# A change to a kernel

A Trainium2 kernel in raw Bass. Each change is traced through the code before it is run; then its result is given, and at the end why.

## The inputs

From the reference program:

~~~python
kernel_name = 'mk_flamingo_gated_d1_seqx_r4_45ca6b'
~~~

The reference program's inputs, by name, type and shape:

~~~text
x: float32 [4, 512, 512]
ctx_512: float32 [4, 64, 128]
g_xattn: float32 [1]
g_ffn: float32 [1]
L0_xattn_Wq: float32 [2048, 512]
L0_xattn_w_kc_q: float32 [16, 128, 384]
L0_xattn_w_kc_kv: float32 [16, 128, 128]
L0_xattn_W_qr: float32 [16, 384, 64]
L0_xattn_W_kr: float32 [16, 128, 64]
L0_xattn_Wo: float32 [512, 2048]
L0_ffn_wq_gate: int32 [1408, 512]
L0_ffn_s_gate: float32 [1408]
L0_ffn_wq_up: int32 [1408, 512]
L0_ffn_s_up: float32 [1408]
L0_ffn_wq_down: int32 [512, 1408]
L0_ffn_s_down: float32 [512]
~~~

## The kernel

This version passes the check below. Parts that the changes do not touch are left out, as marked.

~~~python
import concourse.bass as bass
from concourse import mybir
from contextlib import ExitStack
FP32 = mybir.dt.float32
FP16 = mybir.dt.float16
INT32 = mybir.dt.int32
ALU = mybir.AluOpType
ACT = mybir.ActivationFunctionType
AX = mybir.AxisListType
RMAX = bass.bass_isa.ReduceOp.max
P = 128
B, S, D = 4, 512, 512
H, L = 16, 64
DK = 128
DC = 128
CQ = 384
R = 64
HID = 1408
DCH = D // P
QCH = CQ // P
JCH = HID // P
TPB = S // P
NT = B * TPB
PAIRS = H // 2
BL = B * L
# ... lines 26 to 45 left out
def gated_block(nc, x_d, ctx_d, ctx_swapped_d, cos_d, sin_d, gx_d, gf_d, wq_d, wkcq_d, wkckv_d,
                wqr_d, wkr_d, wo_d, wffn_d, sg_d, su_d, sd_d, out_d):
    ctx = ExitStack()
    with ctx:
        def sb(name, shape, dt):
            return ctx.enter_context(nc.sbuf_tensor(name, shape, dt))
        def sem(name):
            return ctx.enter_context(nc.semaphore(name))
# ... lines 54 to 59 left out
        down_row = sb("down_row", [P, D], FP32)
# ... lines 61 to 102 left out
        wo = v32[:, H * D:2 * H * D].rearrange("p (h n) -> p h n", h=H)
        t2 = work[:, 0:H * BL]
        ex = [work[:, i * HL:(i + 1) * HL] for i in range(2)]
        x2t = work[:, 2048:4096].bitcast(FP16).rearrange("p (s c t) -> p s c t", s=2, c=DCH)
        u_t = work[:, 4096:8192]
        pt = work[:, 4096:6144].bitcast(FP16).rearrange("p (i s q t) -> p i s q t", i=2, s=2, q=PAIRS)
        xn = [work[:, 6144 + i * D:6144 + (i + 1) * D] for i in range(2)]
        xt = work[:, 7168:8192].bitcast(FP16).rearrange("p (i s c t) -> p i s c t", i=2, s=2, c=DCH)
        sil = [work[:, 4096 + i * S:4096 + (i + 1) * S] for i in range(2)]
        hid = [work[:, 5120 + i * S:5120 + (i + 1) * S] for i in range(2)]
        o_sb = [work[:, 6144 + i * D:6144 + (i + 1) * D] for i in range(TPB)]
        junk = g_region[:, 2 * at_end:2 * at_end + 4 * D]
        a1t = g32[:, at_end + 2 * D:at_end + 2 * D + PAIRS * DK].rearrange("p (q k) -> p q k", q=PAIRS)
        krt = spare[:, :].rearrange("p (q n) -> p q n", q=PAIRS)
        xn2 = [spare[:, i * D:(i + 1) * D] for i in range(TPB)]
        def w_hi(m, r):
            return g_region[:, bass.ds(r * B * HL + m * HL, piece_width(r))]
        def staged(r):
            return work[:, 2048 + r % 2 * PIECE:2048 + r % 2 * PIECE + piece_width(r)].bitcast(INT32)
        def staged_again(r):
            at_r = (PPW + r % 2) * B * HL
# ... lines 124 to 126 left out
        def columns(part, m, at_w, width):
            return part(m, at_w // PIECE)[:, at_w % PIECE:at_w % PIECE + width]
        at = PIECES * PIECE
        h_all = v_region[:, at:at + 2 * JCH * S].rearrange("p (s j t) -> p s j t", s=2, j=JCH)
        at += 2 * JCH * S
        w_tmp = v_region[:, at:at + 2 * PIECE].bitcast(FP32)
        def piece_source(m, r):
            return wffn_d[:, bass.ds(m, 1), r * PIECE:r * PIECE + piece_width(r)].rearrange("p a n -> p (a n)")
        psum = ctx.enter_context(nc.psum_tensor("psum", [P, 4096], FP32))
        def slot(n):
            return psum[:, ((n + 3) % 4) * 1024:((n + 3) % 4 + 1) * 1024]
        def scores_ps(i):
            return psum[:, (i % 2) * HL:(i % 2 + 1) * HL]
# ... lines 140 to 145 stand in the diff
            return psum[:, 1024 + (j % 2) * 512:1024 + (j % 2) * 512 + S]
        def bank(i):
            return psum[:, i * 512:(i + 1) * 512]
        def x2t_ps(i):
            return bank((4, 5, (JCH - 2) % 2, 2 + (JCH - 2) % 2)[i])
        def down_ps(i):
            return psum[:, 3072 + (i % 2) * 512:3072 + (i % 2) * 512 + D]
        names = ["g_up", "exp_scale", "v_up", "v_down", "tanh_x", "tanh_f",
                 "attn_gain", "t0", "t1", "h_bound", "h_up", "gate_k", "up_k", "down_k"]
        def s1(name):
            i = names.index(name)
            return sc[:, i:i + 1]
        w_scale = sc[:, 20:23]
        w_inv = sc[:, 23:26]
# ... lines 160 to 168 left out
        x_loaded = [None] + [sem(f"x_loaded{g}") for g in range(1, B)]
        params_loaded = sem("params_loaded")
        piece_loaded = [sem(f"piece_loaded{k}") for k in range(2)]
        out_stored = [sem(f"out_stored{k}") for k in range(TPB)]
# ... lines 173 to 208 left out
        xn_ready = sem("xn_ready")
        xt_filled = sem("xt_filled")
        xt_hi_ready = sem("xt_hi_ready")
# ... lines 212 to 236 left out
        xn2_ready = sem("xn2_ready")
# ... lines 238 to 242 left out
        silu_ready = sem("silu_ready")
        hidden_ready = sem("hidden_ready")
        h_hi_ready = sem("h_hi_ready")
        h_lo_ready = sem("h_lo_ready")
# ... lines 247 to 252 stand in the diff
        def slot_of(stage, n):
            return slot(order.index(f"{stage}{n}"))
        def v_part(s, v):
            return v_all[:, v // 2, s, v % 2 * 2:v % 2 * 2 + 2].rearrange("p b n -> p (b n)")
# ... lines 257 to 260 left out
        def x_tile(t):
            return x_res[:, bass.ds(t, 1), :].rearrange("p a n -> p (a n)")
        block = ctx.enter_context(nc.Block())
        @block.sync
        def _(sp):
            sp.dma_start(ctx_t, ctx_d).then_inc(ctx_loaded, 16)
            sp.dma_start(cos_t, cos_d).then_inc(ctx_loaded, 16)
            for q in range(2):
                half = slice(q * H * R // 2, (q + 1) * H * R // 2)
                sp.dma_start(wkr[:, half], wkr_d[:, half]).then_inc(wkr_loaded[q], 16)
            sp.dma_start(wkckv, wkckv_d).then_inc(wkckv_loaded, 16)
            def load_keys(g):
                sp.dma_start(wqr[:, 4 * g:4 * g + 4], wqr_d[:, 4 * g:4 * g + 4]).then_inc(keys_loaded[g], 16)
                sp.dma_start(wkcq[:, 4 * g:4 * g + 4], wkcq_d[:, 4 * g:4 * g + 4]).then_inc(keys_loaded[g], 16)
            load_keys(0)
            load_keys(1)
            for g, (h0, h1) in enumerate(WO_PARTS):
                sp.dma_start(wo[:, h0:h1], wo_d[:, h0:h1]).then_inc(wo_loaded[g], 16)
            load_keys(2)
            load_keys(3)
            sp.dma_start(gx[:, :], gx_d.partition_broadcast(P)).then_inc(params_loaded, 16)
            sp.dma_start(gf[:, :], gf_d.partition_broadcast(P)).then_inc(params_loaded, 16)
            sp.dma_start(sg[:, :], sg_d).then_inc(params_loaded, 16)
            sp.dma_start(su[:, :], su_d).then_inc(params_loaded, 16)
            sp.dma_start(down_row[:, :], sd_d.partition_broadcast(P)).then_inc(params_loaded, 16)
            for g in range(4):
                sp.dma_start(wq[:, 4 * g:4 * g + 4], wq_d[:, 4 * g:4 * g + 4]).then_inc(wq_loaded[g], 16)
            sp.wait_ge(g_scales_ready, 1)
            for t in range(TPB):
                sp.wait_ge(g_filled, t + 1)
                sp.dma_start(x_tile(t), x_d[:, t, :]).then_inc(first_x_loaded[t], 16)
            for g in range(1, B):
                sp.wait_ge(g_filled, 4 * g + 4)
                sp.dma_start(x_res[:, TPB * g:TPB * g + TPB], x_d[:, TPB * g:TPB * g + TPB]).then_inc(x_loaded[g], 16)
            def load_piece(m, r, wait=True):
                if wait:
                    sp.wait_ge(piece_cast, m * PPW + r - 1)
                    sp.wait_ge(piece_maxed, m * PPW + r - 1)
                sp.dma_start(staged(r), piece_source(m, r)).then_inc(piece_loaded[r % 2], 16)
            load_piece(0, 0, wait=False)
            load_piece(0, 1, wait=False)
            with sp.Fori(0, 2) as m:
# ... lines 303 to 308 left out
            sp.wait_ge(big_ready, 1)
            again = sp.value_load(big[0:1, 0:1], min_val=0, max_val=1)
            with sp.If(again != 0):
                for m in range(3):
                    for r in range(PPW):
                        n = m * PPW + r
# ... lines 315 to 327 stand in the diff
            nc.gpsimd.memset(less_zero[:, :], -ZERO_POINT).then_inc(pool_constants, 1)
            pool.wait_ge(pool_constants, 2)
            nc.gpsimd.affine_select(out=ident[:, :], in_=ident[:, :], compare_op=ALU.not_equal, fill=1.0,
# ... lines 331 to 335 left out
            def probabilities(i, m):
                pool.wait_ge(row_inv_ready, i + 1)
                nc.gpsimd.tensor_tensor(by_head(ex[m]), by_head(ex[m]),
                                        row_inv[:, m, :].unsqueeze(2).to_broadcast([P, H, L]), ALU.mult) \
                    .then_inc(probs_ready, 1)
            for n, inverted, ready in ((0, half_inv_ready, half_probs_ready), (1, row_inv_ready, probs_ready)):
                pool.wait_ge(inverted, 1)
                half = ex_half(n).rearrange("p (h l) -> p h l", h=H // 2)
                nc.gpsimd.tensor_tensor(half, half, row_inv[:, 0, n * H // 2:(n + 1) * H // 2].unsqueeze(2)
                                        .to_broadcast([P, H // 2, L]), ALU.mult).then_inc(ready, 1)
            for k in range(1, TPB):
                probabilities(k, k % 2)
            with pool.Fori(1, B) as g:
# ... lines 349 to 354 left out
            with pool.If(again != 0):
                pool.wait_ge(attn_ready, NT)
                pool.wait_ge(ffn_scales_ready, 1)
                pool.wait_ge(piece_cast, PIECES)
                for n in range(PIECES):
# ... lines 360 to 364 left out
                    nc.gpsimd.tensor_scalar(w_tmp[:, 0:w], staged_again(r), -ZERO_POINT, w_scale[:, m:m + 1],
                                            ALU.add, ALU.mult).then_inc(tmp_ready, 1)
                    pool.wait_ge(tmp_ready, n + 1)
                    nc.gpsimd.tensor_copy(w_hi(m, r), w_tmp[:, 0:w]).then_inc(piece_scaled, 1)
# ... lines 369 to 378 stand in the diff
            act.dma_start(sin_t, sin_d).then_inc(ctx_loaded, 16)
            squared = [0]
            def squares_of(w, loaded, parts, g):
                h0, h1 = parts[g]
# ... lines 383 to 385 left out
                nc.scalar.activation(junk[:, 0:(h1 - h0) * D], w[:, h0:h1, :].rearrange("p h n -> p (h n)"),
# ... lines 387 to 389 left out
            for k in range(2):
                act.wait_ge(kr_filled, k + 1)
                nc.scalar.activation(krt[:, 4 * k:4 * k + 4, :].rearrange("p q n -> p (q n)"), slot_of("kr", k),
                                     ACT.Copy).then_inc(kr_copied, 1)
            for k in range(4):
# ... lines 395 to 398 left out
                nc.scalar.activation(u_t[:, k * 1024:(k + 1) * 1024], slot_of("u", k), ACT.Copy) \
                    .then_inc(u_copied, 1)
            def copy_t2(k):
                act.wait_ge(t2_filled, k + 1)
                nc.scalar.activation(t2[:, k * 1024:(k + 1) * 1024], slot_of("t2_", k), ACT.Copy).then_inc(t2_copied, 1)
            def first_part_of_v(v):
                act.wait_ge(v_filled, v + 1)
                nc.scalar.activation(v_part(0, v), slot_of("v", v), ACT.Copy, scale=s1("v_up")).then_inc(v_hi_ready, 1)
# ... lines 407 to 421 left out
            act.wait_ge(params_loaded, 80)
            nc.scalar.activation(s1("tanh_x"), gx[:, :], ACT.Tanh).then_inc(tanh_ready, 1)
            nc.scalar.activation(s1("tanh_f"), gf[:, :], ACT.Tanh).then_inc(tanh_ready, 1)
# ... lines 425 to 430 stand in the diff
                nc.scalar.activation(g_all[:, 0, :, :, h * L:(h + 1) * L].rearrange("p c b l -> p (c b) l"),
                                     slot_of("g", h).rearrange("p (m l) -> p m l", l=L),
                                     ACT.Copy, scale=s1("g_up")).then_inc(g_hi_ready, 1)
                if h == H - 4:
                    act.wait_ge(ln_ready, 1)
# ... lines 436 to 449 stand in the diff
                    act.wait_ge(pt_filled, i)
                    nc.scalar.activation(pt[:, (k + 1) % 2, 0].rearrange("p q t -> p (q t)"), pt_ps, ACT.Copy,
                                         scale=P_SCALE).then_inc(pt_hi_ready, 1)
                if scores and (not isinstance(i, int) or i >= 2):
                    if k == 2 and ln_count is not None:
                        act.wait_ge(ln_ready, ln_count)
                    normalise(xn[k % 2], (i + 2) % NT).then_inc(xn_ready, 1)
                if scores:
                    if isinstance(i, int) and i == 0:
                        for n, shifted, ready in ((0, half_shifted_ready, half_exp_ready),
                                                  (1, shifted_ready, exp_ready)):
                            act.wait_ge(shifted, 1)
                            nc.scalar.activation(ex_half(n), ex_half(n), ACT.Exp, scale=s1("exp_scale")) \
                                .then_inc(ready, 1)
                    else:
                        act.wait_ge(shifted_ready, i + 1)
                        nc.scalar.activation(ex[k % 2], ex[k % 2], ACT.Exp, scale=s1("exp_scale")) \
                            .then_inc(exp_ready, 1)
# ... lines 468 to 473 left out
            for k in range(TPB):
                attention_period(k, k, True, k >= 1, 2)
            act.wait_ge(pool_constants, 2)
            with act.Fori(1, B - 1) as g:
                for k in range(TPB):
                    attention_period(g * TPB + k, k, True, True, g + 2)
                    cast_pieces(g - 1, k)
            for k in range(TPB):
                attention_period((B - 1) * TPB + k, k, True, True)
                cast_pieces(B - 2, k)
                normalise(xn2[k], k).then_inc(xn2_ready, 1)
            def first_parts_of_x2t(b, ps):
                for i in range(TPB):
                    act.wait_ge(x2t_filled, b * TPB + i + 1)
# ... lines 488 to 511 stand in the diff
            def by_batch(a):
                return a.rearrange("p (b l) -> p b l", b=B)
            nc.vector.tensor_tensor(by_batch(kvt[:, :]), by_batch(ctx_t),
                                    cos_t.unsqueeze(1).to_broadcast([P, B, L]), ALU.mult).then_inc(rope_step, 1)
            nc.vector.tensor_tensor(by_batch(ctx_s), by_batch(ctx_s),
                                    sin_t.unsqueeze(1).to_broadcast([P, B, L]), ALU.mult).then_inc(rope_step, 1)
            dve.wait_ge(rope_step, 2)
            nc.vector.tensor_tensor(kvt[:, :], kvt[:, :], ctx_s, ALU.add).then_inc(kv_ready, 1)
# ... lines 520 to 533 left out
            def sum_of_parts(k, k0, k1):
                dve.wait_ge(squares_ready, k1)
                nc.vector.tensor_reduce(tens_max[:, k:k + 1], part_sum[:, k0:k1], AX.X, ALU.add) \
                    .then_inc(tensor_max, 1)
            def fold_bound(first):
                step(nc.vector.tensor_scalar(s1("t0"), all_max[:, first:first + 1], all_max[:, first:first + 1],
                                             float(DK) ** 2, ALU.mult, ALU.mult))
            def fold_scales(first, up, ready):
                squares, t0, t1 = all_max[:, first + 1:first + 2], s1("t0"), s1("t1")
                step(nc.vector.tensor_scalar(t0, t0, squares, TINY, ALU.mult, ALU.max))
                step(nc.vector.tensor_scalar(t1.bitcast(INT32), t0.bitcast(INT32), 1, None, ALU.logical_shift_right))
                step(nc.vector.tensor_scalar(t1.bitcast(INT32), t1.bitcast(INT32), -1.0, float(0x5F3759DF),
                                             ALU.mult, ALU.add))
                nc.vector.tensor_scalar(s1(up), t1, 0.9 * TOP, None, ALU.mult).then_inc(ready, 1)
                dve.wait_ge(ready, 1)
# ... lines 549 to 599 left out
            step(nc.vector.tensor_tensor(s1("attn_gain"), s1("tanh_x"), s1("v_down"), ALU.mult))
            NEWTONS = 3
            LN_STEPS = 3 + 4 * NEWTONS + 1
            def normalisation(call, sets, scale, bias, stages=range(NEWTONS + 2)):
# ... lines 604 to 606 left out
                for stage in stages:
                    done = [0 if stage == 0 else 3 + 4 * (stage - 1)]
                    def after(instruction):
                        instruction.then_inc(ln_step, 1)
                        done[0] += 1
                        dve.wait_ge(ln_step, call * LN_STEPS + done[0])
                    if stage == 0:
                        after(nc.vector.tensor_scalar(v, var, EPS, None, ALU.add))
                        after(nc.vector.tensor_scalar(y.bitcast(INT32), v.bitcast(INT32), 1, None,
                                                      ALU.logical_shift_right))
                        after(nc.vector.tensor_scalar(y.bitcast(INT32), y.bitcast(INT32), -1.0, float(0x5F3759DF),
                                                      ALU.mult, ALU.add))
                    elif stage <= NEWTONS:
                        after(nc.vector.tensor_tensor(c, y, y, ALU.mult))
                        after(nc.vector.tensor_tensor(c, c, v, ALU.mult))
                        after(nc.vector.tensor_scalar(c, c, -0.5, 1.5, ALU.mult, ALU.add))
                        after(nc.vector.tensor_tensor(y, y, c, ALU.mult))
                    else:
                        after(nc.vector.tensor_scalar(scale, y, X_SCALE, None, ALU.mult))
                        nc.vector.scalar_tensor_tensor(out=bias, in0=mean, scalar=-1.0, in1=scale,
                                                       op0=ALU.mult, op1=ALU.mult).then_inc(ln_ready, 1)
            def of_batch(a, b):
                return a[:, bass.ds(b * TPB, TPB)].unsqueeze(1)
            def of_batches(a, b):
                return a[:, bass.ds(b * TPB, 3 * TPB)].rearrange("p (s t) -> p s t", s=3)[:, 0:3:2, :]
            def hold():
                dve.wait_ge(params_loaded, 80)
            def x_statistics(t, m, done, count):
                nc.vector.bn_stats(x_stats[:, m, :], x_tile(t)).then_inc(done, 1)
                hold()
                dve.wait_ge(done, count)
                nc.vector.bn_aggr(meanvar[:, 1, m, :], x_stats[:, m, :]).then_inc(meanvar_ready, 1)
            def first_normalisation(stages):
# ... lines 640 to 646 stand in the diff
                dve.wait_ge(g_hi_ready, h + 1)
                nc.vector.scalar_tensor_tensor(
                    out=g_all[:, 1, :, :, h * L:(h + 1) * L].rearrange("p c b l -> p (c b) l"),
                    in0=slot_of("g", h).rearrange("p (m l) -> p m l", l=L), scalar=s1("g_up"),
                    in1=g_all[:, 0, :, :, h * L:(h + 1) * L].rearrange("p c b l -> p (c b) l"),
                    op0=ALU.mult, op1=ALU.subtract).then_inc(g_lo_ready, 1)
# ... lines 653 to 664 left out
            def first_tile():
                hh = H // 2
                for n, scores, maxed, shifted in (
                        (0, half_scores_ready, half_max_ready, half_shifted_ready),
                        (1, scores_ready, row_max_ready, shifted_ready)):
                    half = scores_ps(0)[:, n * 512:(n + 1) * 512].rearrange("p (h l) -> p h l", h=hh)
                    rows = row_max[:, 0, n * hh:(n + 1) * hh]
                    dve.wait_ge(scores, 1)
                    nc.vector.tensor_reduce(rows, half, AX.X, ALU.max).then_inc(maxed, 1)
                    dve.wait_ge(maxed, 1)
                    nc.vector.tensor_tensor(ex_half(n).rearrange("p (h l) -> p h l", h=hh), half,
                                            rows.unsqueeze(2).to_broadcast([P, hh, L]), ALU.subtract) \
                        .then_inc(shifted, 1)
                for n, exped, summed, inverted in ((0, half_exp_ready, half_sum_ready, half_inv_ready),
                                                   (1, exp_ready, row_sum_ready, row_inv_ready)):
                    rows = slice(n * hh, (n + 1) * hh)
                    dve.wait_ge(exped, 1)
                    nc.vector.tensor_reduce(row_sum[:, 0, rows], ex_half(n).rearrange("p (h l) -> p h l", h=hh),
                                            AX.X, ALU.add).then_inc(summed, 1)
                    dve.wait_ge(summed, 1)
                    nc.vector.reciprocal(row_inv[:, 0, rows], row_sum[:, 0, rows]).then_inc(inverted, 1)
            def attention_period(i, k, scores, probs, attn):
                m = k % 2
                if scores:
                    second_part_of_rows(i + 1, k + 1)
                if scores and isinstance(i, int) and i == 0:
                    first_tile()
                    return
                if scores:
                    dve.wait_ge(scores_ready, i + 1)
                    nc.vector.tensor_reduce(row_max[:, m, :], by_head(scores_ps(k)), AX.X, ALU.max) \
                        .then_inc(row_max_ready, 1)
                    dve.wait_ge(row_max_ready, i + 1)
                    nc.vector.tensor_tensor(by_head(ex[m]), by_head(scores_ps(k)),
                                            row_max[:, m, :].unsqueeze(2).to_broadcast([P, H, L]),
                                            ALU.subtract).then_inc(shifted_ready, 1)
                if probs:
                    dve.wait_ge(pt_hi_ready, i)
                    nc.vector.scalar_tensor_tensor(out=pt[:, (k + 1) % 2, 1].rearrange("p q t -> p (q t)"),
                                                   in0=pt_ps, scalar=P_SCALE,
                                                   in1=pt[:, (k + 1) % 2, 0].rearrange("p q t -> p (q t)"),
                                                   op0=ALU.mult, op1=ALU.subtract).then_inc(pt_lo_ready, 1)
                if scores:
                    dve.wait_ge(exp_ready, i + 1)
                    nc.vector.tensor_reduce(row_sum[:, m, :], by_head(ex[m]), AX.X, ALU.add) \
                        .then_inc(row_sum_ready, 1)
                    dve.wait_ge(row_sum_ready, i + 1)
                    nc.vector.reciprocal(row_inv[:, m, :], row_sum[:, m, :]).then_inc(row_inv_ready, 1)
                if attn:
                    dve.wait_ge(attn_ready, i - 1)
                    nc.vector.scalar_tensor_tensor(out=x_tile(i - 2), in0=out_ps, scalar=s1("attn_gain"),
                                                   in1=x_tile(i - 2), op0=ALU.mult, op1=ALU.add) \
                        .then_inc(x1_ready, 1)
                    hold()
                    dve.wait_ge(x1_ready, i - 1)
                    nc.vector.bn_stats(x1_stats[:, (k + 2) % TPB, :], x_tile(i - 2)).then_inc(x1_stats_ready, 1)
                    hold()
                    dve.wait_ge(x1_stats_ready, i - 1)
                    nc.vector.bn_aggr(meanvar[:, 0, (k + 2) % TPB, :], x1_stats[:, (k + 2) % TPB, :]) \
                        .then_inc(x1_meanvar_ready, 1)
            def maxima_of_pieces(m, k):
                for r in PIECES_OF_PERIOD[k]:
                    dve.wait_ge(piece_loaded[r % 2], m * (16 * PPW // 2) + 16 * (r // 2 + 1))
                    nc.vector.tensor_reduce(ffn_max[:, bass.ds(m * PPW + r, 1)], staged(r), AX.X, ALU.max,
                                            apply_absolute_value=True).then_inc(piece_maxed, 1)
            def next_statistics(g, k):
                if k < 2:
                    for m in (2 * k, 2 * k + 1):
                        if isinstance(g, int):
# ... lines 734 to 736 left out
            for k in range(TPB):
                attention_period(k, k, True, k >= 1, k >= 2)
# ... lines 739 to 741 left out
                if k == 1:
                    dve.wait_ge(meanvar_ready, 2 * TPB)
                    normalisation(1, slice(1, 2), of_batch(ln_scale, 1), of_batch(ln_bias, 1))
            for g in range(2, B):
                dve.wait_ge(x_loaded[g], 16)
            with dve.Fori(1, B - 1) as g:
                for k in range(TPB):
                    attention_period(g * TPB + k, k, True, True, True)
                    next_statistics(g, k)
                    if k == 1:
                        dve.wait_ge(x1_meanvar_ready, g * TPB)
                        dve.wait_ge(meanvar_ready, g * TPB + 2 * TPB)
                        normalisation(g + 1, slice(0, 2), of_batches(ln_scale, g - 1), of_batches(ln_bias, g - 1))
                    maxima_of_pieces(g - 1, k)
            for k in range(TPB):
                attention_period((B - 1) * TPB + k, k, True, True, True)
                if k == 1:
                    dve.wait_ge(x1_meanvar_ready, (B - 1) * TPB)
                    normalisation(B, slice(0, 1), of_batch(ln_scale, B - 2), of_batch(ln_bias, B - 2))
                maxima_of_pieces(B - 2, k)
            def second_parts_of_x2t(b, ps):
                for i in range(TPB):
                    dve.wait_ge(x2t_hi_ready, b * TPB + i + 1)
                    nc.vector.tensor_tensor(x2t[:, 1, :, i * P:(i + 1) * P],
# ... lines 766 to 773 stand in the diff
            dve.wait_ge(piece_maxed, PIECES)
            nc.vector.tensor_reduce(tens_max[:, 4:7], ffn_max[:, :].rearrange("p (m n) -> p m n", m=3),
                                    AX.X, ALU.max).then_inc(tensor_max, 1)
# ... lines 777 to 780 left out
            step(nc.vector.tensor_scalar(w_bound, all_max[:, 4:7], ZERO_POINT, None, ALU.add))
            step(nc.vector.reciprocal(w_scale, w_bound))
            step(nc.vector.tensor_scalar(w_scale, w_scale, EXACT, 1.0, ALU.mult, ALU.subtract))
            step(nc.vector.tensor_tensor(w_scale, w_scale, w_big, ALU.mult))
            step(nc.vector.tensor_scalar(w_scale, w_scale, 1.0, None, ALU.add))
            step(nc.vector.reciprocal(w_inv, w_scale))
            step(nc.vector.tensor_tensor(s1("t0"), w_bound[:, 0:1], w_bound[:, 1:2], ALU.mult))
            step(nc.vector.tensor_tensor(s1("t0"), s1("t0"), all_max[:, 7:8], ALU.mult))
            step(nc.vector.tensor_scalar(s1("h_bound"), s1("t0"), float(D) * D, TINY, ALU.mult, ALU.max))
            step(nc.vector.reciprocal(s1("t1"), s1("h_bound")))
            step(nc.vector.tensor_scalar(s1("gate_k"), w_inv[:, 0:1], 1.0 / X_SCALE, None, ALU.mult))
            step(nc.vector.tensor_scalar(s1("up_k"), w_inv[:, 1:2], s1("t1"), TOP / X_SCALE, ALU.mult, ALU.mult))
            step(nc.vector.tensor_scalar(s1("down_k"), w_inv[:, 2:3], s1("h_bound"), 1.0 / TOP, ALU.mult, ALU.mult))
            step(nc.vector.tensor_tensor(s1("down_k"), s1("down_k"), s1("tanh_f"), ALU.mult))
            step(nc.vector.tensor_scalar(sg[:, :], sg[:, :], s1("gate_k"), None, ALU.mult))
            step(nc.vector.tensor_scalar(su[:, :], su[:, :], s1("up_k"), None, ALU.mult))
            nc.vector.tensor_scalar(down_row[:, :], down_row[:, :], s1("down_k"), None, ALU.mult) \
                .then_inc(ffn_scales_ready, 1)
            attention_period(NT + 1, 1, False, False, True)
            dve.wait_ge(x1_meanvar_ready, NT)
            normalisation(B + 1, slice(0, 1), of_batch(ln_scale, B - 1), of_batch(ln_bias, B - 1))
# ... lines 802 to 808 stand in the diff
                    nc.vector.scalar_tensor_tensor(out=hid[j % 2], in0=up_ps(j), scalar=su[:, j:j + 1],
                                                   in1=sil[j % 2], op0=ALU.mult, op1=ALU.mult) \
                        .then_inc(hidden_ready, 1)
# ... lines 812 to 822 stand in the diff
            for _ in range(WARM_UPS):
                nc.tensor.transpose(pt_ps[:, 0:P], ident[:, :], ident[:, :])
            pe.wait_ge(kv_ready, 1)
            for q in range(PAIRS):
                if q % 4 == 0:
                    pe.wait_ge(wkr_loaded[q // 4], 16)
                last = nc.tensor.matmul(slot_of("kr", q // 4)[:, q % 4 * BL:(q % 4 + 1) * BL], wkr[:, q * P:(q + 1) * P], kvt[:, :],
                                        start=True, stop=True)
                if q % 4 == 3:
                    last.then_inc(kr_filled, 1)
            def make_u(k):
                for h in range(4 * k, 4 * k + 4):
                    last = nc.tensor.matmul(slot_of("u", k)[:, (h % 4) * BL:(h % 4 + 1) * BL],
                                            wkckv[:, h * DK:(h + 1) * DK], kvt[:, :], start=True, stop=True)
                last.then_inc(u_filled, 1)
            def make_a1(k):
                for q in range(4 * k, 4 * k + 4):
                    if q % 2 == 0:
                        pe.wait_ge(keys_loaded[q // 2], 32)
                    for c in range(QCH):
                        for h in (2 * q, 2 * q + 1):
                            half = (h % 2) * R
                            last = nc.tensor.matmul(slot_of("a1_", k)[half:half + R, q % 4 * DK:(q % 4 + 1) * DK],
                                                    wqr[:, h, c, :], wkcq[:, h, c, :],
                                                    start=c == 0, stop=c == QCH - 1)
                last.then_inc(a1_filled, 1)
            def make_t2(k):
                for h in range(4 * k, 4 * k + 4):
                    half = (h % 2) * R
                    at_h = (t2_at(h) % 4) * BL
                    last = nc.tensor.matmul(slot_of("t2_", k)[:, at_h:at_h + BL], a1t[half:half + R, h // 2, :],
                                            krt[half:half + R, h // 2, :], start=True, stop=True)
                last.then_inc(t2_filled, 1)
            def make_v(v):
# ... lines 857 to 859 left out
                for m in range(2):
                    b = v % 2 * 2 + m
                    for h in (2 * q, 2 * q + 1):
                        half = (h % 2) * L
                        at_u = h * BL + b * L
                        last = nc.tensor.matmul(slot_of("v", v)[half:half + L, m * D:(m + 1) * D],
                                                u_t[:, at_u:at_u + L], wo[:, h, :], start=True, stop=True)
                last.then_inc(v_filled, 1)
# ... lines 868 to 904 left out
            def transpose_rows(dst, src):
                for c in range(DCH):
                    last = nc.tensor.transpose(dst[:, c * P:(c + 1) * P], src[:, c * P:(c + 1) * P], ident[:, :])
# ... lines 908 to 916 stand in the diff
                    pe.wait_ge(v_lo_ready, 2 * PAIRS - 3 + h)
                else:
                    pe.wait_ge(g_lo_ready, h - 3)
                for c in range(DCH):
                    last = nc.tensor.matmul(slot_of("g", h)[:, c * BL:(c + 1) * BL], wq[:, h, c * P:(c + 1) * P],
                                            t2[:, t2_at(h) * BL:(t2_at(h) + 1) * BL], start=True, stop=True)
                last.then_inc(g_filled, 1)
            def g_at(s, c, b, n):
                return g_region[:, bass.ds((s * DCH + c) * B * HL + b * HL + n * 512, 512)]
            def v_at(q, s, b):
                return v_region[:, bass.ds((q * 2 + s) * B * D + b * D, D)]
# ... lines 928 to 936 stand in the diff
                        pe.wait_ge(g_lo_ready, H - 2)
                        for n in range(HL // 512):
                            if n == 1:
                                last.then_inc(half_scores_ready, 1)
                                pe.wait_ge(g_lo_ready, H)
                            for c in range(DCH):
                                for sx, sy in ((0, 0), (0, 1), (1, 0)):
                                    last = nc.tensor.matmul(scores_ps(k)[:, n * 512:(n + 1) * 512],
                                                            xt[:, m, sx, c, :], g_at(sy, c, b, n),
                                                            start=c == 0 and sx + sy == 0,
                                                            stop=c == DCH - 1 and sx == 1)
                    else:
                        for c in range(DCH):
                            for sx, sy in ((0, 0), (0, 1), (1, 0)):
                                for n in range(HL // 512):
                                    last = nc.tensor.matmul(scores_ps(k)[:, n * 512:(n + 1) * 512],
                                                            xt[:, m, sx, c, :], g_at(sy, c, b, n),
                                                            start=c == 0 and sx + sy == 0,
                                                            stop=c == DCH - 1 and sx == 1)
                    last.then_inc(scores_ready, 1)
                if probs:
                    if isinstance(i, int) and i == 1:
                        pe.wait_ge(half_probs_ready, 1)
                    pe.wait_ge(probs_ready, i)
                    if not isinstance(i, int) or i >= 2:
                        pe.wait_ge(pt_lo_ready, i - 1)
                    for q in range(PAIRS):
                        last = nc.tensor.transpose(pt_ps[:, q * P:(q + 1) * P],
                                                   ex[(k + 1) % 2][:, q * P:(q + 1) * P], ident[:, :])
                    last.then_inc(pt_filled, 1)
                if attn:
                    pe.wait_ge(pt_lo_ready, i - 1)
                    if not isinstance(i, int) or i >= 3:
                        pe.wait_ge(x1_ready, i - 2)
                    bb = b if k % TPB >= 2 else b - 1
                    for q in range(PAIRS):
                        for sx, sy in ((0, 0), (0, 1), (1, 0)):
                            last = nc.tensor.matmul(out_ps, pt[:, k % 2, sx, q, :], v_at(q, sy, bb),
                                                    start=q == 0 and sx + sy == 0,
                                                    stop=q == PAIRS - 1 and sx == 1)
                    last.then_inc(attn_ready, 1)
            for k in range(TPB):
                attention_period(k, k, 0, True, k >= 1, k >= 2)
            with pe.Fori(1, B) as g:
                for k in range(TPB):
                    attention_period(g * TPB + k, k, g, True, True, True)
            def transpose_batch(b, ps):
                for i in range(TPB):
# ... lines 985 to 991 stand in the diff
                                                     (1, up_ps(j), up_filled, hidden_ready)):
                            if j >= 2:
# ... lines 994 to 1019 stand in the diff
            attention_period(NT + 1, 1, B, False, False, True)
            pe.wait_ge(pt_lo_ready, NT)
            pe.wait_ge(xt_lo_ready, NT + 1)
            pe.wait_ge(piece_cast, PIECES)
# ... lines 1024 to 1030 left out
def kernel(x, ctx_512, g_xattn, g_ffn, L0_xattn_Wq, L0_xattn_w_kc_q, L0_xattn_w_kc_kv, L0_xattn_W_qr,
# ... lines 1032 to 1046 left out
    laid = [
        ("x", a["x"].reshape(NT, P, D).transpose(1, 0, 2)),
# ... lines 1049 to 1054 left out
        ("wq", a["wq"].reshape(H, DK, D).transpose(1, 0, 2)),
# ... lines 1056 to 1059 left out
        ("wo", a["wo"].T.reshape(H, DK, D).transpose(1, 0, 2)),
        ("wffn", np.stack([a["wg"].T.reshape(DCH, P, HID).transpose(1, 0, 2).reshape(P, W_COLS),
# ... lines 1062 to 1078 left out
~~~

## The check

Each version is built for the chip and then run in the instruction-level simulator with its race detector on. The run must end, and the outputs must be finite and agree with the reference within bounds. A version can fail by a data race, a semaphore race, a deadlock, NaN or inf, wrong values, a read of memory that it has not written, or a refusal by the build. The simulator fills memory that was never written with NaN and refuses most reads of bytes that still belong to an earlier tile. The race detector takes semaphore waits and drains, with what follows from them, as order. Queue order serves between TensorE's matmuls and transposes, except in the row-tile case below; on another engine it does not order a compute instruction's write after an earlier compute instruction's read, whatever the distance. It also counts as data races, when nothing orders them, two engines on one PSUM bank and 32-partition quadrant, reads included; two matmuls from different row tiles of one tiling mode into one bank and quadrant; and two Pool instructions in which different Q7 cores both read or both write the same 16 partitions, the cores being counted from each operand's start partition. A wait on an engine's compute instruction covers its earlier compute instructions. Most reads of SBUF or PSUM bytes last written under another tensor's name are refused, padding included.

## Change 1, to the kernel above

~~~diff
--- before.py
+++ after.py
@@ -140,6 +140,8 @@
         pt_ps = psum[:, 2048:3072]
         out_ps = psum[:, 3072:3584]
         xt_ps = psum[:, 3584:4096]
+        def rows_ps(t):
+            return out_ps if isinstance(t, int) and t == 1 else xt_ps
         def gate_ps(j):
             return psum[:, (j % 2) * 512:(j % 2) * 512 + S]
         def up_ps(j):
@@ -247,6 +249,9 @@
         down_filled = sem("down_filled")
         down_scaled = sem("down_scaled")
         out_ready = sem("out_ready")
+        half_down_filled = sem("half_down_filled")
+        half_down_scaled = sem("half_down_scaled")
+        half_out_ready = sem("half_out_ready")
         order = ["kr0", "kr1", "u0", "u1", "u2", "a1_0", "u3", "t2_0", "t2_1"]
         order += [f"v{v}" for v in range(PAIRS - 1)] + ["a1_1", f"v{PAIRS - 1}", "t2_2", "t2_3"]
         order += [f"v{v}" for v in range(PAIRS, 2 * PAIRS)] + [f"g{h}" for h in range(H)]
@@ -315,13 +320,21 @@
                         if n >= 2:
                             sp.wait_ge(piece_split, n - 1)
                         sp.dma_start(staged_again(r), piece_source(m, r)).then_inc(piece_loaded[r % 2], 16)
-            with sp.Fori(0, B) as b:
+            def store(b, i):
+                sp.wait_ge(out_ready, b * TPB + i + 1)
+                sp.dma_start(out_d[:, bass.ds(b * TPB + i, 1), :], o_sb[i].rearrange("p (a n) -> p a n", a=1)) \
+                    .then_inc(out_stored[i], 16)
+            with sp.Fori(0, B - 1) as b:
                 for i in range(TPB):
-                    sp.wait_ge(out_ready, b * TPB + i + 1)
-                    sp.dma_start(out_d[:, bass.ds(b * TPB + i, 1), :], o_sb[i].rearrange("p (a n) -> p a n", a=1)) \
-                        .then_inc(out_stored[i], 16)
+                    store(b, i)
+            for i in range(TPB - 1):
+                store(B - 1, i)
+            for ready, count, n in ((half_out_ready, 1, 0), (out_ready, NT, 1)):
+                half = slice(n * D // 2, (n + 1) * D // 2)
+                sp.wait_ge(ready, count)
+                sp.dma_start(out_d[:, NT - 1, half], o_sb[TPB - 1][:, half]).then_inc(out_stored[TPB - 1], 16)
             for i in range(TPB):
-                sp.wait_ge(out_stored[i], 16 * (B + 1))
+                sp.wait_ge(out_stored[i], 16 * (B + 1 + (i == TPB - 1)))
         @block.gpsimd
         def _(pool):
             nc.gpsimd.memset(ident[:, :], 0.0).then_inc(pool_constants, 1)
@@ -369,10 +382,6 @@
                     pool.wait_ge(piece_scaled, n + 1)
                     nc.gpsimd.tensor_tensor(w_lo(m, r), w_tmp[:, 0:w], w_hi(m, r), ALU.subtract) \
                         .then_inc(piece_split, 1)
-            with pool.Fori(0, B) as b:
-                for i in range(TPB):
-                    pool.wait_ge(down_scaled, b * TPB + i + 1)
-                    nc.gpsimd.tensor_tensor(o_sb[i], o_sb[i], x_tile(b * TPB + i), ALU.add).then_inc(out_ready, 1)
         @block.scalar
         def _(act):
             act.dma_start(ctx_s, ctx_swapped_d).then_inc(ctx_loaded, 16)
@@ -425,6 +434,10 @@
             def normalise(dst, t):
                 return nc.scalar.activation(dst, x_tile(t), ACT.Identity, scale=ln_scale[:, bass.ds(t, 1)],
                                             bias=ln_bias[:, bass.ds(t, 1)])
+            def first_part_of_rows(t, k):
+                act.wait_ge(xt_filled, t + 1)
+                nc.scalar.activation(xt[:, k % 2, 0].rearrange("p c t -> p (c t)"), rows_ps(t), ACT.Copy) \
+                    .then_inc(xt_hi_ready, 1)
             act.wait_ge(g_scales_ready, 1)
             for h in range(H):
                 act.wait_ge(g_filled, h + 1)
@@ -436,14 +449,10 @@
                     for t in range(2):
                         normalise(xn[t], t).then_inc(xn_ready, 1)
                 if h == H - 2:
-                    act.wait_ge(xt_filled, 1)
-                    nc.scalar.activation(xt[:, 0, 0].rearrange("p c t -> p (c t)"), xt_ps, ACT.Copy) \
-                        .then_inc(xt_hi_ready, 1)
+                    first_part_of_rows(0, 0)
             def attention_period(i, k, scores, probs, ln_count=None):
                 if scores:
-                    act.wait_ge(xt_filled, i + 2)
-                    nc.scalar.activation(xt[:, (k + 1) % 2, 0].rearrange("p c t -> p (c t)"), xt_ps, ACT.Copy) \
-                        .then_inc(xt_hi_ready, 1)
+                    first_part_of_rows(i + 1, k + 1)
                     if isinstance(i, int) and i < 2:
                         normalise(xn[k % 2], i + 2).then_inc(xn_ready, 1)
                 if probs:
@@ -488,24 +497,28 @@
                     nc.scalar.activation(x2t[:, 0, :, i * P:(i + 1) * P],
                                          ps(i).rearrange("p (c t) -> p c t", c=DCH), ACT.Copy) \
                         .then_inc(x2t_hi_ready, 1)
+            attention_period(NT, 0, False, True)
             act.wait_ge(piece_cast, PIECES)
             act.wait_ge(piece_maxed, PIECES)
             first_parts_of_x2t(0, bank)
-            attention_period(NT, 0, False, True)
             act.wait_ge(ffn_scales_ready, 1)
-            with act.Fori(0, B) as b:
+            def batch(b, last):
                 for j in range(JCH):
                     act.wait_ge(gate_filled, b * JCH + j + 1)
                     nc.scalar.activation(sil[j % 2], gate_ps(j), ACT.Silu, scale=sg[:, j:j + 1]) \
                         .then_inc(silu_ready, 1)
                     act.wait_ge(hidden_ready, b * JCH + j + 1)
                     nc.scalar.activation(h_all[:, 0, j, :], hid[j % 2], ACT.Copy).then_inc(h_hi_ready, 1)
-                    if j in (1, 3, 5, 7):
+                    if j in (1, 3, 5, 7) and not last:
                         if j == 1:
                             act.wait_ge(ln_ready, B + 2)
                         i = j // 2
-                        normalise(xn2[i], (b * TPB + TPB + i) % NT).then_inc(xn2_ready, 1)
-                first_parts_of_x2t(b + 1, x2t_ps)
+                        normalise(xn2[i], b * TPB + TPB + i).then_inc(xn2_ready, 1)
+                if not last:
+                    first_parts_of_x2t(b + 1, x2t_ps)
+            with act.Fori(0, B - 1) as b:
+                batch(b, False)
+            batch(B - 1, True)
         @block.vector
         def _(dve):
             dve.wait_ge(ctx_loaded, 64)
@@ -640,7 +653,7 @@
                 normalisation(0, slice(1, 2), of_batch(ln_scale, 0), of_batch(ln_bias, 0), stages)
             def second_part_of_rows(i, k):
                 dve.wait_ge(xt_hi_ready, i + 1)
-                nc.vector.tensor_tensor(xt[:, k % 2, 1].rearrange("p c t -> p (c t)"), xt_ps,
+                nc.vector.tensor_tensor(xt[:, k % 2, 1].rearrange("p c t -> p (c t)"), rows_ps(i),
                                         xt[:, k % 2, 0].rearrange("p c t -> p (c t)"),
                                         ALU.subtract).then_inc(xt_lo_ready, 1)
             for h in range(H):
@@ -766,8 +779,9 @@
                                             ps(i).rearrange("p (c t) -> p c t", c=DCH),
                                             x2t[:, 0, :, i * P:(i + 1) * P], ALU.subtract) \
                         .then_inc(x2t_lo_ready, 1)
+            attention_period(NT, 0, False, True, False)
             second_parts_of_x2t(0, bank)
-            attention_period(NT, 0, False, True, True)
+            attention_period(NT, 0, False, False, True)
             step(nc.vector.tensor_tensor(sgsu[:, :], sg[:, :], su[:, :], ALU.mult))
             nc.vector.tensor_reduce(tens_max[:, 7:8], sgsu[:, :], AX.X, ALU.max,
                                     apply_absolute_value=True).then_inc(tensor_max, 1)
@@ -802,7 +816,7 @@
             for i in range(TPB):
                 dve.sem_inc(out_stored[i], 16)
             dve.wait_ge(ffn_scales_ready, 1)
-            with dve.Fori(0, B) as b:
+            def batch(b, last):
                 for j in range(JCH):
                     dve.wait_ge(up_filled, b * JCH + j + 1)
                     dve.wait_ge(silu_ready, b * JCH + j + 1)
@@ -812,11 +826,29 @@
                     dve.wait_ge(h_hi_ready, b * JCH + j + 1)
                     nc.vector.tensor_tensor(h_all[:, 1, j, :], hid[j % 2], h_all[:, 0, j, :], ALU.subtract) \
                         .then_inc(h_lo_ready, 1)
-                second_parts_of_x2t(b + 1, x2t_ps)
-                for i in range(TPB):
+                if not last:
+                    second_parts_of_x2t(b + 1, x2t_ps)
+                for i in range(TPB - last):
                     dve.wait_ge(down_filled, b * TPB + i + 1)
                     dve.wait_ge(out_stored[i], 16 * (b + 1))
                     nc.vector.tensor_tensor(o_sb[i], down_ps(i), down_row[:, :], ALU.mult).then_inc(down_scaled, 1)
+                    dve.wait_ge(down_scaled, b * TPB + i + 1)
+                    nc.vector.tensor_tensor(o_sb[i], o_sb[i], x_tile(b * TPB + i), ALU.add).then_inc(out_ready, 1)
+            with dve.Fori(0, B - 1) as b:
+                batch(b, False)
+            batch(B - 1, True)
+            i = TPB - 1
+            dve.wait_ge(out_stored[i], 16 * B)
+            for filled, scaled, ready, n in ((half_down_filled, half_down_scaled, half_out_ready, 0),
+                                             (down_filled, down_scaled, out_ready, 1)):
+                half = slice(n * D // 2, (n + 1) * D // 2)
+                count = NT if n else 1
+                dve.wait_ge(filled, count)
+                nc.vector.tensor_tensor(o_sb[i][:, half], down_ps(i)[:, half], down_row[:, half], ALU.mult) \
+                    .then_inc(scaled, 1)
+                dve.wait_ge(scaled, count)
+                nc.vector.tensor_tensor(o_sb[i][:, half], o_sb[i][:, half], x_tile(NT - 1)[:, half], ALU.add) \
+                    .then_inc(ready, 1)
         @block.tensor
         def _(pe):
             pe.wait_ge(ident_ready, 1)
@@ -908,9 +940,10 @@
                 return last
             for h in range(H):
                 if h == H - 1:
-                    pe.wait_ge(xn_ready, 1)
+                    pe.wait_ge(xn_ready, 2)
                     pe.wait_ge(g_lo_ready, H - 3)
-                    transpose_rows(xt_ps, xn[0]).then_inc(xt_filled, 1)
+                    for t in range(2):
+                        transpose_rows(rows_ps(t), xn[t]).then_inc(xt_filled, 1)
                 if h % 4 == 0:
                     pe.wait_ge(wq_loaded[h // 4], 16)
                 if h < 4:
@@ -928,9 +961,11 @@
             def attention_period(i, k, b, scores, probs, attn):
                 if scores:
                     m = k % 2
-                    pe.wait_ge(xn_ready, i + 2)
+                    if not (isinstance(i, int) and i == 0):
+                        pe.wait_ge(xn_ready, i + 2)
                     pe.wait_ge(xt_lo_ready, i + 1)
-                    transpose_rows(xt_ps, xn[(k + 1) % 2]).then_inc(xt_filled, 1)
+                    if not (isinstance(i, int) and i == 0):
+                        transpose_rows(xt_ps, xn[(k + 1) % 2]).then_inc(xt_filled, 1)
                     if not isinstance(i, int) or i >= 2:
                         pe.wait_ge(shifted_ready, i - 1)
                     if isinstance(i, int) and i == 0:
@@ -985,7 +1020,7 @@
                     pe.wait_ge(xn2_ready, b * TPB + i + 1)
                     transpose_rows(ps(i), xn2[i]).then_inc(x2t_filled, 1)
             def feed_forward(parts):
-                with pe.Fori(0, B) as b:
+                def batch(b, last):
                     pe.wait_ge(x2t_lo_ready, b * TPB + TPB)
                     for j in range(JCH):
                         for m, ps, filled, freed in ((0, gate_ps(j), gate_filled, silu_ready),
@@ -994,26 +1029,34 @@
                                 pe.wait_ge(freed, b * JCH + j - 1)
                             for c in range(DCH):
                                 for sx, w in parts:
-                                    last = nc.tensor.matmul(ps, columns(w, m, c * HID + j * P, P), x2t[:, sx, c, :],
+                                    done = nc.tensor.matmul(ps, columns(w, m, c * HID + j * P, P), x2t[:, sx, c, :],
                                                             start=c == 0 and (sx, w) == parts[0],
                                                             stop=c == DCH - 1 and (sx, w) == parts[-1])
-                            last.then_inc(filled, 1)
-                    pe.wait_ge(silu_ready, b * JCH + JCH - 1)
-                    pe.wait_ge(hidden_ready, b * JCH + JCH - 1)
-                    transpose_batch(b + 1, x2t_ps)
+                            done.then_inc(filled, 1)
+                    if not last:
+                        pe.wait_ge(silu_ready, b * JCH + JCH - 1)
+                        pe.wait_ge(hidden_ready, b * JCH + JCH - 1)
+                        transpose_batch(b + 1, x2t_ps)
                     pe.wait_ge(h_lo_ready, b * JCH + JCH - 1)
                     for i in range(TPB):
                         if i >= 2:
                             pe.wait_ge(down_scaled, b * TPB + i - 1)
-                        for j in range(JCH):
-                            if i == 0 and j == JCH - 1:
-                                pe.wait_ge(h_lo_ready, b * JCH + JCH)
-                            for sx, w in parts:
-                                last = nc.tensor.matmul(down_ps(i), h_all[:, sx, j, i * P:(i + 1) * P],
-                                                        columns(w, 2, j * D, D),
-                                                        start=j == 0 and (sx, w) == parts[0],
-                                                        stop=j == JCH - 1 and (sx, w) == parts[-1])
-                        last.then_inc(down_filled, 1)
+                        halves = 2 if last and i == TPB - 1 else 1
+                        for n in range(halves):
+                            width = D // halves
+                            for j in range(JCH):
+                                if i == 0 and j == JCH - 1:
+                                    pe.wait_ge(h_lo_ready, b * JCH + JCH)
+                                for sx, w in parts:
+                                    done = nc.tensor.matmul(down_ps(i)[:, n * width:(n + 1) * width],
+                                                            h_all[:, sx, j, i * P:(i + 1) * P],
+                                                            columns(w, 2, j * D + n * width, width),
+                                                            start=j == 0 and (sx, w) == parts[0],
+                                                            stop=j == JCH - 1 and (sx, w) == parts[-1])
+                            done.then_inc(down_filled if n == halves - 1 else half_down_filled, 1)
+                with pe.Fori(0, B - 1) as b:
+                    batch(b, False)
+                batch(B - 1, True)
             pe.wait_ge(shifted_ready, NT)
             transpose_batch(0, bank)
             attention_period(NT, 0, B, False, True, True)
~~~

### Trace

1. The hunks, in order.
- `rows_ps(t)`: tile 1 goes to `out_ps` (columns 3072:3584, bank 6), all other tiles to `xt_ps` (bank 7).
- Three new semaphores: `half_down_filled`, `half_down_scaled`, `half_out_ready`.
- SP: the last batch is peeled, tile 15 is stored in two halves, and the final wait on `out_stored[3]` is 16 higher.
- Pool: the residual add loop is removed.
- ACT: helper `first_part_of_rows`, reading `rows_ps(t)`.
- ACT: `attention_period(NT, ...)` moves ahead of `first_parts_of_x2t(0, bank)`; the last batch drops the `xn2` normalise and the `x2t` copy.
- DVE: `second_part_of_rows` reads `rows_ps(i)`.
- DVE: period NT is split into probs, `second_parts_of_x2t`, attn.
- DVE: the residual add moves here; tile 15 is scaled and added in halves of `down_ps(3)`.
- PE: tiles 0 and 1 are both transposed at `h == H - 1`; period 0 loses its transpose.
- PE: the last batch is peeled; the down matmul of tile 15 is split into two halves.

2. Is bank 6 free when PE transposes tile 1 into it at h = 15? `order` has 9 + 7 + 4 + 8 = 28 names before `g0`, so `g{h}` has index 28 + h and `slot` gives (31 + h) % 4. g13 takes slot 0, g14 slot 1, g15 slot 2, and g12 takes 43 % 4 = 3, columns 3072:4096, banks 6 and 7. PE waits `g_lo_ready >= H - 3` = 13, which is the DVE read of g12. That read follows `dve.wait_ge(g_hi_ready, h + 1)`, so the ACT read is covered too. No later g stage uses slot 3, so bank 6 is free.

3. Can `pe.wait_ge(xn_ready, 2)` be met? ACT normalises tiles 0 and 1 at `h == H - 4`, after `g_filled` 13 and `ln_ready` 1. PE has issued g0 to g14 by then, so no cycle passes through PE. `xt_filled` goes to 1 and then 2, both from PE, and period i ≥ 1 brings it to i + 2, the value ACT waits for.

4. Do readers of tiles 0 and 1 collide? ACT reads bank 7 at `xt_filled` 1 while PE may still write bank 6: separate banks. In period 0 ACT reads bank 6 after `xt_filled` 2, and DVE reads it after `xt_hi_ready` 2. The next PE write to `out_ps` is the attn matmul of period 2, behind `pe.wait_ge(xt_lo_ready, i + 1)` with i = 1, value 2. The transpose of period 1 into bank 7 needs only `xt_lo_ready` 1 and has 2. ACT rewrites `xn[0]` in period 0 after `xt_filled` 2, which covers both transposes. Inside `Fori`, `i` is no int and `xt_ps` is chosen on all three engines. These accesses are ordered.

5. Does the reordering at period NT = 16 deadlock? PE runs `transpose_batch(0, bank)` and then period 16. The transposes need `xn2_ready` 1 to 4, given by ACT in the loop before. The probs part of PE needs `probs_ready` 16 and `pt_lo_ready` 15, then raises `pt_filled` to 16. ACT copies `pt` and then `x2t`; DVE waits `pt_hi_ready` 16, then `x2t_hi_ready`, then `attn_ready` 15. PE's attn part needs `pt_lo_ready` 15 and `x1_ready` 14, both from period 15. No cycle forms. `bank(0..3)` and `pt_ps` (banks 4, 5) are disjoint. DVE writes `x2t[:, 1]` after `x2t_hi_ready`, which follows ACT's waits on `piece_cast` and `piece_maxed`, so the `staged` bytes are released.

6. Counts of the peeled batch. For b = 0, 1, 2 `xn2_ready`, `x2t_filled` and `x2t_lo_ready` reach 8, 12, 16; batch 3 waits `x2t_lo_ready >= 3 * 4 + 4` = 16. The normalise index tops out at 2·4 + 4 + 3 = 15, so the dropped `% NT` is harmless. With `transpose_batch` go the waits on `silu_ready` and `hidden_ready` at 43; they guarded `x2t_ps`, which batch 3 no longer writes. The down matmuls write banks 6 and 7 behind `h_lo_ready` 43, a DVE instruction that follows the DVE reads of `down_ps` in batch 2.

7. The residual add on DVE. Write then read of `o_sb[i]` is closed by `dve.wait_ge(down_scaled, b * TPB + i + 1)`. All operands are fp32 SBUF starting at partition 0. The next write of `o_sb[i]` waits `out_stored[i] >= 16 * (b + 1)`, and that store follows `out_ready`. `TPB - last` is 3 for `True`. `down_scaled` and `out_ready` reach 15, and the second half brings both to NT = 16. `out_stored[3]` sums 16 (seed) + 3·16 + 2·16 = 96 = 16·(4 + 1 + 1). The two half stores share that semaphore, but the DVE wait for 64 precedes both, and SP waits for the full 96. These counts agree.

8. Do the two accumulation groups in bank 7 spoil each other? `down_ps(3)` is columns 3584:4096. Half 0 is columns 3584:3840 and half 1 is 3840:4096, both in bank 7 on all 128 partitions. The Trainium skill, "PSUM — Partial Sum Buffer", states that a first matmul clears the written-bits of the bank and leaves the data. Half 0 is complete before half 1 starts, since matmuls finish in program order, so its sums survive. The groups alone give right values.

9. Is the DVE read of half 0 ordered against the PE writes of half 1? PE, for b = 3, i = 3: waits `down_scaled >= 14`, runs n = 0, and ends with `done.then_inc(half_down_filled, 1)`. It then enters n = 1 directly. The only wait inside, `if i == 0 and j == JCH - 1`, does not fire for i = 3. So 11 × len(parts) matmuls write bank 7 with no wait on DVE. DVE, for n = 0: `dve.wait_ge(half_down_filled, 1)`, then `tensor_tensor(o_sb[i][:, half], down_ps(i)[:, half], ...)` reads bank 7, all four quadrants. Its other waits, `out_stored[3] >= 64`, `down_filled >= 15` and `down_scaled >= 15`, concern earlier work. `down_filled >= 16` comes only after this read. PE never waits on `half_down_scaled`; only DVE does. Neither access precedes the other. The same page of the Trainium skill states that disjoint columns of one bank and quadrant still collide, and the check counts two engines on one bank and quadrant as a data race. This is a PSUM bank conflict.

10. The lines after `pe.wait_ge(piece_cast, PIECES)` that call `feed_forward` are left out; the split lies in `batch(B - 1, True)`, which runs for any `parts`. The remaining half accesses are closed: SP reads `o_sb[3][:, 0:256]` after `half_out_ready` while DVE writes columns 256:512, disjoint SBUF bytes. The sliced DMA and `columns(w, 2, j * D + n * width, width)` cover a subrange of the old operands.

11. Weighing. Steps 2 to 8 close, with no deadlock, miscount or illegal operand found in the printed lines. Step 9 leaves the DVE read of half 0 of `down_ps(3)` unordered against the PE writes of half 1 in bank 7, and the missing order holds on every schedule. The forecast is a data race at the last tile, reported as a PSUM bank conflict.

Verdict before the run: it fails with a data race (chance of passing: 4 in 100).

### Result

The version failed with a data race.

~~~text
PsumBankConflict: PSUM bank conflict (core 0): DVE READ(psum) and the earlier PE WRITE(psum) both use PSUM bank 7, partitions 0-31, and nothing orders them: the earlier instruction is PE instruction #2339 and engine DVE is only synchronized with PE instructions through #2319.
Prior Instruction I-4938 :  PE Matmult out=[dt.float32@psum_set+3840:[[4096, 128], [1, 256]]] in=[dt.float16@g_region_set+19200:[[32768, 128], [1, 256]], dt.float16@v_region_set+29056:[[32768, 128], [1, 128]]] start_tensor_calc=False stop_tensor_calc=False tile_size=(128, 128) tile_position=(0, 0) 
Current Instruction I-2135 : DVE TensorTensor wait:S[half_down_filled]>=1 out=[dt.float32@work_set+7680:[[8192, 128], [1, 256]]] in=[dt.float32@psum_set+3584:[[4096, 128], [1, 256]], dt.float32@down_row_set:[[512, 128], [1, 256]]] op=AluOpType.mult  update:S[half_down_scaled]++1
~~~

## Trying a fix

Step 9 found this: the DVE instruction waiting `half_down_filled` reads bank 7 at 3584; PE instruction #2339 writes 3840 there, DVE being synchronized only through #2319. The halves need separate banks; bank 4 suits half 1, since batch 3's `x2t_lo_ready` wait (16) frees it.

~~~diff
--- before.py
+++ after.py
@@ -845,5 +845,5 @@
                 count = NT if n else 1
                 dve.wait_ge(filled, count)
-                nc.vector.tensor_tensor(o_sb[i][:, half], down_ps(i)[:, half], down_row[:, half], ALU.mult) \
+                nc.vector.tensor_tensor(o_sb[i][:, half], (bank(4) if n else down_ps(i))[:, half], down_row[:, half], ALU.mult) \
                     .then_inc(scaled, 1)
                 dve.wait_ge(scaled, count)
@@ -1049,5 +1049,5 @@
                                     pe.wait_ge(h_lo_ready, b * JCH + JCH)
                                 for sx, w in parts:
-                                    done = nc.tensor.matmul(down_ps(i)[:, n * width:(n + 1) * width],
+                                    done = nc.tensor.matmul((bank(4) if n else down_ps(i))[:, n * width:(n + 1) * width],
                                                             h_all[:, sx, j, i * P:(i + 1) * P],
                                                             columns(w, 2, j * D + n * width, width),
~~~

Half 1 is written and read in bank 4, so PE no longer touches bank 7 while DVE reads half 0. Bank 4 last held `x2t_ps(0)`; its ACT and DVE reads precede `x2t_lo_ready` 16, and batch 3 writes no `x2t_ps`. Gate and up stay in banks 0 to 3. No semaphore count changes. The remaining risk is a fault hidden behind the first, such as the final half stores. Chance of passing: 92 in 100.

The patched version passed the check.

The run confirms that parting the halves removes the conflict and that no other fault showed; the patched version was not run on a chip. The patch cures the fault and keeps the overlap of the DVE read with half 1. It takes bank 4 for half 1 and adds no wait. The halves need not lie in separate banks for the order alone: a PE wait on `half_down_scaled` before half 1 would also give it, at the cost of that overlap.

## Why change 1 failed

The rule stands in the check and in the Trainium skill, "PSUM — Partial Sum Buffer": two engines may not use one bank and quadrant at once, even on disjoint columns. Before the change, `down_filled` came after the last matmul into the bank, and `pe.wait_ge(down_scaled, b * TPB + i - 1)` held back the next write to it in the same batch.

A run on a chip would be harmed whenever the accesses overlap: that page reports a collision error and mostly wrong data for the reader (not run here).

The trace in hindsight. The forecast was right, and by the right cause. Step 9 decided it; step 8, on the accumulation groups, holds but does not bear on the order between engines. Step 10 rested on left-out lines, the call of `feed_forward`; the message shows that the split ran. The patched version changes only the bank in which half 1 of tile 15 is written and read, so its simulator run agrees with the closures of steps 2 to 7; it shows nothing about the chip.

To carry over. When a matmul output is split by columns so that an engine can read the first part early, check that the parts lie in different PSUM banks, or that PE waits for the read before it writes the next part. Disjoint columns of one bank and quadrant do not keep two engines apart.
